# A change to a kernel

A Trainium2 kernel in raw Bass. Each change is traced through the code before it is run; then its result is given, and at the end why.

## The inputs

From the reference program:

~~~python
kernel_name = 'mk_cond_resid_d4_seqx_r4_03d825'
~~~

The reference program's inputs, by name, type and shape:

~~~text
x: float32 [64, 64, 512]
itok_B_1_198: int32 [64]
itok_B_0_7: int32 [64]
itok_B_0_6: int32 [64]
itok_B_0_3: int32 [64]
L0_cond_weights: float32 [200, 64, 64]
L1_cond_weights: float32 [8, 64, 64]
L2_cond_W: float32 [512, 512]
L2_cond_A: float32 [8, 16, 512]
L2_cond_Bm: float32 [8, 512, 16]
L2_cond_scalings: float32 [8]
L3_cond_W_base: float32 [512, 512]
L3_cond_Wt: float32 [512, 512]
L3_cond_A: float32 [4, 16, 512]
L3_cond_B_w: float32 [4, 512, 16]
L3_cond_Wp: float32 [512, 512]
L3_cond_scaling: float32 [4]
~~~

## The kernel

This version passes the check below.

~~~python
from contextlib import ExitStack
import concourse.bass as bass
from concourse import mybir
F32 = mybir.dt.float32
F32R = mybir.dt.float32r
I32 = mybir.dt.int32
ALU = mybir.AluOpType
ACT = mybir.ActivationFunctionType
ET = mybir.EngineType
NP = 32
KC = 4
NX = 4
NS = 4
NTA = 4
NV = 8
NM = 4
NY = 4
NO = 3
NU = 2
WARM = 4
QB = 4
A3T, A2T, B2T, B3T, A2N = 0, 256, 768, 1280, 1536
WA_COLS = 2048
ID, MB, AM, SC2, SC3 = 0, 128, 130, 138, 139
CC_COLS = 140
def build(nc, xT, wa, cc, w2, wbt, wt, wpt, w0t, w1, ivec, ireg, out):
    vd = nc.dram_tensor("v_table", (384, 512), F32).ap()
    with ExitStack() as ctx:
        def sb(name, shape, dt=F32):
            return ctx.enter_context(nc.sbuf_tensor(name, shape, dt))
        X = sb("X", [128, NX, 2, KC, 128])
        XS = sb("XS", [128, NS, KC, 256], F32R)
        FH = sb("FH", [128, KC, 512], F32R)
        FL = sb("FL", [128, KC, 512], F32R)
        TA2 = sb("TA2", [128, 8, 8, 16], F32R)
        TA3 = sb("TA3", [128, 8, 4, 8, 16], F32R)
        TAP = sb("TAP", [128, NTA, 8, 64], F32R)
        VP = sb("VP", [128, NV, 512], F32R)
        G3S = VP[:, :, :].rearrange("p (k h) n -> p k h n", h=2)
        W0G = sb("W0G", [128, 2 * QB, 64])
        BD0 = sb("BD0", [128, 2 * QB, 128])
        BD1 = sb("BD1", [128, 2 * QB, 128])
        W1I = sb("W1I", [128, 8, 64])
        MS = sb("MS", [128, NM, 2, 128], F32R)
        YS = sb("YS", [128, NY, 2, 512], F32R)
        W2S = YS
        OUT = sb("OUT", [128, NO, 2, 512])
        WPT = OUT[:, 0:2, :, :].rearrange("p a b n -> p (a b) n")
        B2S = sb("B2S", [128, KC, 2, 128], F32R)
        CU = sb("CU", [128, NU, 256])
        DU = sb("DU", [128, NU, 256])
        UU = sb("UU", [128, NU, 128])
        US = sb("US", [128, NU, 2, 128], F32R)
        WA = sb("WA", [128, WA_COLS])
        CC = sb("CC", [128, CC_COLS])
        W2 = sb("W2", [128, KC, 512])
        G3 = sb("G3", [128, KC, 512])
        WT = sb("WT", [128, KC, 512])
        W1R = sb("W1R", [128, 8, 64])
        PT = sb("PT", [128, KC, 64])
        IDR = sb("IDR", [128, 64], F32R)
        AMS = sb("AMS", [128, 8])
        BDM = W1R[:, :, :].rearrange("p a n -> p (a n)")
        BDS = sb("BDS", [128, 2, 512], F32R)
        A2S = sb("A2S", [128, 2, 512], F32R)
        B3S = sb("B3S", [128, KC, 2, 64], F32R)
        WPS = TA3[:, :, :, :, :].rearrange("p a e c r -> p (a e c r)").rearrange(
            "p (k h n) -> p k h n", k=KC, h=2)
        PTS = VP[:, 6, :].rearrange("p (k h n) -> p k h n", k=KC, h=2)
        BS = VP[:, 7, :]
        T3 = sb("T3", [128, 2, 512])
        WTS = XS[:, :, :, :].rearrange("p s c n -> p (s c n)").rearrange(
            "p (k h n) -> p k h n", k=KC, h=2)
        A3S = TAP[:, 0, :, :].rearrange("p (k h) n -> p k h n", h=2)
        V2S = sb("V2S", [128, 2, 512], F32R)
        V3S = sb("V3S", [64, 2, 512], F32R)
        IV = sb("IV", [128, 66], I32)
        IX = sb("IX", [128, 64], I32)
        IR = sb("IR", [1, 192], I32)
        bank = {n: ctx.enter_context(nc.psum_tensor(n, [128, 512], F32))
                for n in ("Y0", "Y1", "Y2", "Z0", "Z1", "U0", "U1", "M")}
        PTB, BASEB, BPB = bank["U0"], bank["U0"], bank["M"]
        PPB, V3B, V2B = bank["U1"], bank["U1"], bank["Y2"]
        A3B = [bank[n] for n in ("M", "Z1", "U1", "Z0")]
        FB = [bank[n] for n in ("Y0", "Y1", "Z0", "Z1")]
        LASTB = [bank[f"Y{(NP - 3) % 3}"], bank[f"Y{(NP - 2) % 3}"]]
        def sem(name):
            return ctx.enter_context(nc.semaphore(name))
        done = {e: sem(f"s_{e}") for e in ("pe", "act", "dve", "pool")}
        place = {e: {} for e in done}
        steps = {e: [] for e in done}
        s_in = {n: sem(f"s_{n}") for n in ("ix", "cc", "wa", "wt", "wpt", "w1")}
        s_w2 = [sem(f"s_w2{k}") for k in range(KC)]
        s_wbt = [sem(f"s_wbt{k}") for k in range(KC)]
        s_x = [sem(f"s_x{i}") for i in range(NX)]
        s_o = [sem(f"s_o{i}") for i in range(NO)]
        s_v = [sem(f"s_v{i}") for i in range(NV)]
        s_g = [sem(f"s_g{i}") for i in range(2)]
        s_vt = sem("s_vt")
        def step(e, name, fn):
            steps[e].append(fn)
            place[e][name] = len(steps[e])
        def after(eng, e, *name):
            eng.wait_ge(done[e], place[e][name])
        def prod(eng, o, pairs):
            for n, (l, r) in enumerate(pairs):
                last = eng.matmul(o, l, r, start=(n == 0), stop=(n == len(pairs) - 1))
            return last
        def twice(ap, n=64):
            return ap.rearrange("p (o n) -> p o n", o=1).broadcast_to([128, 2, n])
        def wa_k(at, n, k):
            return WA[:, at + n * k:at + n * (k + 1)]
        def pe_warm(eng):
            after(eng, "pool", "zero")
            z = BD0[:, 0:4, :].rearrange("p a n -> p (a n)")
            for _ in range(WARM):
                last = eng.matmul(bank["Y2"][:, 0:256], BD0[:, 0, :], z[:, 0:256], start=True, stop=True)
            return last
        def pe_f(k, l, r):
            def f(eng):
                if (l, r) == (0, 0):
                    after(eng, "act", "w2h", k)
                    after(eng, "dve" if k == 0 else "act", "g3h", k)
                elif r:
                    after(eng, "dve" if k == 0 else "pool", "g3l", k)
                else:
                    after(eng, "pool" if k == 0 else "dve", "w2l", k)
                for c in range(KC):
                    t = slice(128 * c, 128 * c + 128)
                    last = eng.matmul(FB[c][:, :], W2S[:, k, l, t], G3S[:, k, r, :],
                                      start=(k == 0 and l + r == 0), stop=(k == KC - 1 and r == 1))
                return last
            return f
        def pe_v2(eng):
            after(eng, "dve", "b2l")
            return prod(eng, V2B[:, :], [(B2S[:, k, l, :], G3S[:, k, r, :])
                                         for k in range(KC) for l, r in ((0, 0), (0, 1), (1, 0))])
        def pe_p(eng):
            after(eng, "dve", "a3tl")
            for k in range(KC):
                after(eng, "dve", "wtl", k)
                for r in range(2):
                    last = eng.matmul(PPB[:, :], A3S[:, k, :, :].rearrange("p h n -> p (h n)"), WTS[:, k, r, :],
                                      start=(k + r == 0), stop=(k + r == KC))
            return last
        def pe_pt(eng):
            after(eng, "act", "pc")
            after(eng, "dve", "idr")
            for c in range(KC):
                last = eng.matmul(PTB[:, 128 * c:128 * c + 128], T3[:, 0, 128 * c:128 * c + 128],
                                  twice(IDR[:, :].bitcast(F32)), start=True, stop=True)
            return last
        def pe_v3(eng):
            after(eng, "dve", "b3l")
            after(eng, "act", "pc")
            for k in range(KC):
                after(eng, "dve", "wpl", k)
                for r in range(2):
                    last = eng.matmul(V3B[:, :], B3S[:, k, :, :].rearrange("p h n -> p (h n)"), WPS[:, k, r, :],
                                      start=(k + r == 0), stop=(k + r == KC))
            return last
        def pe_bp(eng):
            after(eng, "act", "pt")
            return prod(eng, BPB[:, 0:128], [(wa_k(B2T, 128, k), twice(PT[:, k, :])) for k in range(KC)])
        def pe_base(eng):
            after(eng, "act", "pt")
            after(eng, "dve", "ptl")
            for k in range(KC):
                for r in range(2):
                    last = eng.matmul(BASEB[:, :], PTS[:, k, :, :].rearrange("p h n -> p (h n)"), W2S[:, k, r, :],
                                      start=(k + r == 0), stop=(k + r == KC))
            return last
        def pe_a3(k):
            def f(eng):
                after(eng, "act", "bsh")
                after(eng, "dve", "bsl")
                after(eng, "dve", "idr")
                after(eng, "dve", "a2nl")
                after(eng, "dve", "bdl")
                if k == 1:
                    after(eng, "dve", "fl", 3)
                if k == 2:
                    after(eng, "dve", "v3d")
                if k == 3:
                    after(eng, "dve", "fl", 2)
                t = slice(128 * k, 128 * k + 128)
                repeat = IDR[:, :].rearrange("p (o n) -> p o n", o=1).broadcast_to([128, 8, 64])
                return prod(eng, A3B[k][:, :], [(BS[:, t], repeat)] +
                            [(A2S[:, l, t], BDS[:, r, :]) for l, r in ((0, 0), (0, 1), (1, 0))])
            return f
        def pe_m(i):
            def f(eng):
                after(eng, "pool", "bd", i // QB)
                if i == 0:
                    after(eng, "dve", "a3l", 0)
                else:
                    after(eng, "dve", "ml", i - 1)
                s = i % (2 * QB)
                return eng.matmul(bank["M"][:, 0:128], BD0[:, s, :], BD1[:, s, :], start=True, stop=True)
            return f
        def pe_lr1(i):
            def f(eng):
                after(eng, "dve", "xl", i)
                after(eng, "dve", "tap", i)
                if i == 0:
                    after(eng, "dve", "bsd")
                elif i == 1:
                    after(eng, "dve", "a3l", 2)
                else:
                    after(eng, "dve", "du", i - 2)
                return prod(eng, bank[f"U{i % 2}"][:, 0:256],
                            [(TAP[:, i % NTA, 2 * k:2 * k + 2, :].rearrange("p h n -> p (h n)"),
                              XS[:, i % NS, k, :]) for k in range(KC)])
            return f
        def pe_main(i):
            def f(eng):
                after(eng, "dve", "xl", i)
                if i < 3:
                    after(eng, "dve", "fl", 3)
                    after(eng, "dve", "v2l")
                else:
                    after(eng, "dve", "yl", i - 3)
                o, s = bank[f"Y{i % 3}"][:, :], i % NS
                for k in range(KC):
                    hi, lo = XS[:, s, k, 0:128], XS[:, s, k, 128:256]
                    eng.matmul(o, hi, FH[:, k, :], start=(k == 0), stop=False)
                    eng.matmul(o, hi, FL[:, k, :], start=False, stop=False)
                    last = eng.matmul(o, lo, FH[:, k, :], start=False, stop=False)
                return last
            return f
        def pe_lr2(i):
            def f(eng):
                o = bank[f"Y{i % 3}"][:, :]
                after(eng, "dve", "ul", i)
                eng.wait_ge(s_v[i % NV], 16 * (i // NV + 1))
                eng.matmul(o, US[:, i % NU, 0, :], VP[:, i % NV, :], start=False, stop=False)
                return eng.matmul(o, US[:, i % NU, 1, :], VP[:, i % NV, :], start=False, stop=True)
            return f
        def pe_left(i):
            def f(eng):
                after(eng, "dve", "yl", i)
                after(eng, "dve", "ml", i)
                if i < 2:
                    after(eng, "dve", "a3l", 3)
                if i >= 2:
                    after(eng, "act", "out", i - 2)
                m, y = MS[:, i % NM, :, :], YS[:, i % NY, :, :]
                return prod(eng, bank[f"Z{i % 2}"][:, :],
                            [(m[:, 0, :], y[:, 0, :]), (m[:, 0, :], y[:, 1, :]), (m[:, 1, :], y[:, 0, :])])
            return f
        def pe_lefth(h):
            def f(eng):
                i = NP - 1
                after(eng, "dve", "yl", i)
                after(eng, "dve", "ml", i)
                m, y = MS[:, i % NM, :, :], YS[:, i % NY, :, 256 * h:256 * h + 256]
                return prod(eng, LASTB[h][:, 0:256],
                            [(m[:, 0, :], y[:, 0, :]), (m[:, 0, :], y[:, 1, :]), (m[:, 1, :], y[:, 0, :])])
            return f
        def act_copy(out_, in_, *waits):
            def f(eng):
                for w in waits:
                    w(eng)
                return eng.activation(out_, in_, ACT.Copy)
            return f
        def w_step(e, *name):
            return lambda eng: after(eng, e, *name)
        def w_sem(s, v):
            return lambda eng: eng.wait_ge(s, v)
        def act_vh(dst, src, scale, *waits):
            def f(eng):
                for w in waits:
                    w(eng)
                return eng.activation(dst, src, ACT.Copy, scale=scale)
            return f
        def act_xh(i):
            def f(eng):
                g = i // 2
                eng.wait_ge(s_x[g % NX], 16 * (g // NX + 1))
                if i < NS:
                    after(eng, "pe", "p")
                if i >= NS:
                    after(eng, "pe", "main", i - NS)
                    after(eng, "pe", "lr1", i - NS)
                return eng.activation(XS[:, i % NS, :, 0:128], X[:, g % NX, i % 2, :, :], ACT.Copy)
            return f
        def act_cu(i):
            def f(eng):
                after(eng, "pe", "lr1", i)
                if i >= NU:
                    after(eng, "dve", "du", i - NU)
                u = bank[f"U{i % 2}"]
                eng.activation(CU[0:64, i % NU, :], u[64:128, 0:256], ACT.Copy)
                return eng.activation(CU[64:128, i % NU, :], u[0:64, 0:256], ACT.Copy)
            return f
        def act_uh(i):
            def f(eng):
                after(eng, "dve", "uu", i)
                if i >= NU:
                    after(eng, "pe", "lr2", i - NU)
                for b in range(2):
                    c = slice(64 * b, 64 * b + 64)
                    last = eng.activation(US[:, i % NU, 0, c], UU[:, i % NU, c], ACT.Copy,
                                          scale=CC[:, MB + b:MB + b + 1])
                return last
            return f
        def act_mh(i):
            def f(eng):
                after(eng, "pe", "m", i)
                if i >= NM:
                    after(eng, "pe", "left", i - NM)
                return eng.activation(MS[:, i % NM, 0, :], bank["M"][:, 0:128], ACT.Copy)
            return f
        def act_yh(i):
            def f(eng):
                after(eng, "pe", "lr2", i)
                if i >= NY:
                    after(eng, "pe", "left", i - NY)
                return eng.activation(YS[:, i % NY, 0, :], bank[f"Y{i % 3}"][:, :], ACT.Copy)
            return f
        def act_out(i):
            def f(eng):
                g = i // 2
                after(eng, "pe", "left", i)
                if g >= NO:
                    eng.wait_ge(s_o[g % NO], 16 * (g // NO))
                return eng.activation(OUT[:, g % NO, i % 2, :], bank[f"Z{i % 2}"][:, :], ACT.Copy)
            return f
        def act_outh(h):
            def f(eng):
                g = NP // 2 - 1
                after(eng, "pe", "lefth", h)
                eng.wait_ge(s_o[g % NO], 16 * (g // NO))
                return eng.activation(OUT[:, g % NO, 1, 256 * h:256 * h + 256],
                                      LASTB[h][:, 0:256], ACT.Copy)
            return f
        def f32(ap):
            return ap.bitcast(F32)
        def minus(dst, src, high, *waits):
            def f(eng):
                for w in waits:
                    w(eng)
                return eng.tensor_tensor(dst, src, f32(high), ALU.subtract)
            return f
        def plus_identity(t, s, k):
            def f(eng):
                eng.wait_ge(s_in["cc"], 16)
                eng.wait_ge(s, 16)
                d = t[:, k, 128 * k:128 * k + 128]
                return eng.tensor_tensor(d, d, CC[:, ID:ID + 128], ALU.add)
            return f
        def dve_idx(eng):
            eng.wait_ge(s_in["ix"], 32)
            eng.tensor_scalar(IX[:, 0:32], IV[:, 0:32], 64.0, None, ALU.mult)
            return eng.tensor_scalar(IX[:, 32:64], IV[:, 32:64], 16.0, None, ALU.mult)
        def dve_idx2(eng):
            after(eng, "dve", "idx")
            for j in range(2):
                t = IX[:, 32 * j:32 * j + 32]
                last = eng.tensor_tensor(t, t, IV[:, 64 + j:65 + j].broadcast_to([128, 32]), ALU.add)
            return last
        def dve_w1(eng):
            eng.wait_ge(s_in["w1"], 32)
            eng.wait_ge(s_in["cc"], 16)
            for h in range(2):
                p = slice(64 * h, 64 * h + 64)
                last = eng.tensor_tensor(W1I[p, :, :], W1R[p, :, :],
                                         CC[p, 64 * h:64 * h + 64].rearrange("p (o n) -> p o n", o=1)
                                         .broadcast_to([64, 8, 64]), ALU.add)
            return last
        def dve_idr(eng):
            return eng.tensor_tensor(IDR[:, :], CC[:, ID:ID + 64], CC[:, ID + 64:ID + 128], ALU.add)
        def dve_ams(eng):
            eng.wait_ge(s_in["cc"], 16)
            return eng.tensor_scalar(AMS[:, :], CC[:, AM:AM + 8], CC[:, SC2:SC2 + 1], None, ALU.mult)
        def dve_bdm(eng):
            after(eng, "pe", "bp")
            after(eng, "dve", "ams")
            return eng.tensor_tensor(BDM[:, :].rearrange("p (a n) -> p a n", a=8),
                                     BPB[:, 0:64].rearrange("p (o n) -> p o n", o=1).broadcast_to([128, 8, 64]),
                                     AMS[:, :].rearrange("p (a o) -> p a o", o=1).broadcast_to([128, 8, 64]),
                                     ALU.mult)
        def ta3(k, h):
            return TA3[:, :, :, 2 * k + h, :].rearrange("p a e r -> p (a e) r")
        def dve_vl(dst, src, scale, high, *waits):
            def f(eng):
                for w in waits:
                    w(eng)
                return eng.scalar_tensor_tensor(out=dst, in0=src, scalar=scale, in1=f32(high),
                                                op0=ALU.mult, op1=ALU.subtract)
            return f
        def dve_xl(i):
            def f(eng):
                after(eng, "act", "xh", i)
                return eng.tensor_tensor(XS[:, i % NS, :, 128:256], X[:, (i // 2) % NX, i % 2, :, :],
                                         f32(XS[:, i % NS, :, 0:128]), ALU.subtract)
            return f
        def dve_tap(i, sel):
            def f(eng):
                if i >= NTA:
                    after(eng, "pe", "lr1", i - NTA)
                if i == 0:
                    after(eng, "dve", "a3l", 3)
                    after(eng, "dve", "a2l")
                for b in range(2):
                    a, e = sel[2 * i + b]
                    c = 32 * b
                    eng.tensor_copy(TAP[:, i % NTA, :, c:c + 16],
                                    TA2[:, bass.DynSlice(a, 1), :, :].rearrange("p o k r -> p (o k) r"))
                    last = eng.tensor_copy(TAP[:, i % NTA, :, c + 16:c + 32],
                                           TA3[:, bass.DynSlice(a, 1), bass.DynSlice(e, 1), :, :]
                                           .rearrange("p o q k r -> p (o q k) r"))
                return last
            return f
        def dve_du(i):
            def f(eng):
                after(eng, "act", "cu", i)
                if i >= NU:
                    after(eng, "dve", "uu", i - NU)
                return eng.tensor_tensor(DU[:, i % NU, :], bank[f"U{i % 2}"][:, 0:256], CU[:, i % NU, :], ALU.add)
            return f
        def dve_uu(i):
            def f(eng):
                after(eng, "dve", "du", i)
                if i >= NU:
                    after(eng, "act", "uh", i - NU)
                    after(eng, "dve", "ul", i - NU)
                d = DU[:, i % NU, :]
                return eng.tensor_tensor(UU[:, i % NU, :], d[:, 0:128], d[:, 128:256], ALU.add)
            return f
        def dve_ul(i):
            def f(eng):
                after(eng, "act", "uh", i)
                for b in range(2):
                    c = slice(64 * b, 64 * b + 64)
                    last = eng.scalar_tensor_tensor(out=US[:, i % NU, 1, c], in0=UU[:, i % NU, c],
                                                    scalar=CC[:, MB + b:MB + b + 1],
                                                    in1=f32(US[:, i % NU, 0, c]), op0=ALU.mult, op1=ALU.subtract)
                return last
            return f
        def dve_out(i):
            def f(eng):
                g = i // 2
                after(eng, "pe", "left", i)
                eng.wait_ge(s_o[g % NO], 16 * (g // NO))
                return eng.tensor_copy(OUT[:, g % NO, i % 2, :], bank[f"Z{i % 2}"][:, :])
            return f
        def dve_ml(i):
            return minus(MS[:, i % NM, 1, :], bank["M"][:, 0:128], MS[:, i % NM, 0, :],
                         w_step("act", "mh", i))
        def dve_yl(i):
            return minus(YS[:, i % NY, 1, :], bank[f"Y{i % 3}"][:, :], YS[:, i % NY, 0, :],
                         w_step("act", "yh", i))
        def pool_zero(eng):
            return eng.memset(BD0[:, :, :], 0.0)
        def pool_zero1(eng):
            return eng.memset(BD1[:, :, :], 0.0)
        def pool_g3l(k):
            if k == 0:
                return minus(W2S[:, 0, 1, :], W2[:, 0, :], W2S[:, 0, 0, :], w_step("act", "w2h", 0))
            return minus(G3S[:, k, 1, :], G3[:, k, :], G3S[:, k, 0, :], w_step("act", "g3h", k))
        def pool_w0(q, least=0, most=QB):
            def f(eng):
                if q == 0:
                    after(eng, "dve", "idx2")
                if q >= 2:
                    after(eng, "pool", "bd", max(q - 2, 1))
                for j in range(least, most):
                    i = QB * q + j
                    eng.indirect_dma_start(out=W0G[:, i % (2 * QB), :], out_offset=None, in_=w0t,
                                           in_offset=bass.IndirectOffsetOnAxis(ap=IX[:, i:i + 1], axis=0)
                                           ).then_inc(s_g[q % 2], 16)
            return f
        def pool_v(i):
            def f(eng):
                after(eng, "pool", "bd", max(i // QB, 1))
                if i == 0:
                    eng.wait_ge(s_vt, 64)
                if i >= NV:
                    after(eng, "pe", "lr2", i - NV)
                elif i >= NV - 2:
                    after(eng, "pe", "a3", KC - 1)
                eng.indirect_dma_start(out=f32(VP[:, i % NV, :]), out_offset=None, in_=vd,
                                       in_offset=bass.IndirectOffsetOnAxis(ap=IX[:, 32 + i:33 + i], axis=0)
                                       ).then_inc(s_v[i % NV], 16)
            return f
        def pool_bd(q, sel):
            def f(eng):
                if q == 0:
                    after(eng, "pe", "warm")
                    after(eng, "pool", "g3l", KC - 1)
                    after(eng, "dve", "w1i")
                    eng.wait_ge(s_in["cc"], 16)
                if q >= 2:
                    after(eng, "pe", "m", QB * (q - 1) - 1)
                for g in range(q, 2 if q < 2 else min(q + 2, NP // QB)):
                    eng.wait_ge(s_g[g % 2], 16 * QB * (g // 2 + 1))
                if q >= 2:
                    for i in range(QB * (q - 1), QB * q):
                        eng.wait_ge(s_v[i % NV], 16 * (i // NV + 1))
                for j in range(QB):
                    i = QB * q + j
                    for b in range(2):
                        p, c = slice(64 * b, 64 * b + 64), slice(64 * b, 64 * b + 64)
                        eng.tensor_copy(BD1[p, i % (2 * QB), c],
                                        W1I[p, bass.DynSlice(sel[2 * i + b], 1), :].rearrange("p o n -> p (o n)"))
                r = slice(QB * (q % 2), QB * (q % 2) + QB)
                for b in range(2):
                    p, c = slice(64 * b, 64 * b + 64), slice(64 * b, 64 * b + 64)
                    last = eng.tensor_tensor(BD0[p, r, c], W0G[p, r, :],
                                             CC[p, 64 * b:64 * b + 64].rearrange("p (o n) -> p o n", o=1)
                                             .broadcast_to([64, QB, 64]), ALU.add)
                return last
            return f
        step("pe", ("warm",), pe_warm)
        for k in range(KC):
            for l, r in ((0, 0), (0, 1), (1, 0)) if k == 0 else ((0, 0), (1, 0), (0, 1)):
                step("pe", ("f", k, l, r), pe_f(k, l, r))
        step("pe", ("p",), pe_p)
        step("pe", ("v2",), pe_v2)
        step("pe", ("pt",), pe_pt)
        step("pe", ("v3",), pe_v3)
        step("pe", ("base",), pe_base)
        step("pe", ("bp",), pe_bp)
        step("pe", ("main", 0), pe_main(0))
        for k in range(KC):
            step("pe", ("a3", k), pe_a3(k))
        fns = {"main": pe_main, "m": pe_m, "lr1": pe_lr1, "lefth": pe_lefth, "lr2": pe_lr2, "left": pe_left}
        order = [("m", 0), ("main", 1), ("lr1", 0), ("lr1", 1), ("main", 2),
                 ("lr2", 0), ("lr2", 1), ("lr1", 2), ("m", 1), ("lr1", 3), ("left", 0)]
        for i in range(3, NP - 1):
            order += [("main", i), ("lr2", i - 1), ("lr1", i + 1), ("m", i - 1), ("left", i - 2)]
        i = NP - 1
        order += [("lr2", i - 1), ("main", i), ("m", i - 1), ("lr2", i), ("left", i - 2), ("m", i),
                  ("left", i - 1), ("lefth", 0), ("lefth", 1)]
        for name, i in order:
            step("pe", (name, i), fns[name](i))
        sc2, sc3 = CC[:, SC2:SC2 + 1], CC[0:64, SC3:SC3 + 1]
        a2v = WA[:, A2T:A2T + 512].rearrange("p (k a r) -> p k a r", k=KC, a=8)
        def act_a2h(eng):
            eng.wait_ge(s_in["wa"], 16)
            for k in range(KC):
                last = eng.activation(TA2[:, :, 2 * k, :], a2v[:, k, :, :], ACT.Copy)
            return last
        def dve_a2l(eng):
            after(eng, "act", "a2h")
            for k in range(KC):
                last = eng.tensor_tensor(TA2[:, :, 2 * k + 1, :], a2v[:, k, :, :], f32(TA2[:, :, 2 * k, :]),
                                         ALU.subtract)
            return last
        b2v = WA[:, B2T:B2T + 512].rearrange("p (k n) -> p k n", k=KC)
        a3v = WA[:, A3T:A3T + 256].rearrange("p (k n) -> p k n", k=KC)
        b3v = WA[:, B3T:B3T + 256].rearrange("p (k n) -> p k n", k=KC)
        a2n = WA[:, A2N:A2N + 512]
        last_f = ("pe", "f", KC - 1, 0, 1)
        step("act", ("w2h", 0), act_copy(W2S[:, 0, 0, :], W2[:, 0, :], w_step("dve", "g2", 0)))
        for k in range(1, KC):
            step("act", ("w2h", k), act_copy(W2S[:, k, 0, :], W2[:, k, :], w_step("dve", "g2", k)))
            step("act", ("g3h", k), act_copy(G3S[:, k, 0, :], G3[:, k, :], w_step("dve", "g3", k)))
        step("act", ("b2h",), act_copy(B2S[:, :, 0, :], b2v, w_sem(s_in["wa"], 16)))
        step("act", ("b3h",), act_copy(B3S[:, :, 0, :], b3v, w_sem(s_in["wa"], 16)))
        step("act", ("a3th",), act_copy(A3S[:, :, 0, :], a3v))
        step("act", ("a2h",), act_a2h)
        for k in range(KC):
            step("act", ("wth", k), act_copy(WTS[:, k, 0, :], WT[:, k, :], w_sem(s_in["wt"], 16)))
        for c in range(KC):
            step("act", ("fh", c), act_copy(FH[:, c, :], FB[c][:, :], w_step(*last_f)))
        step("act", ("pc",), act_copy(T3[:, 0, :], PPB[:, :], w_step("pe", "p")))
        for k in range(KC):
            step("act", ("wph", k), act_copy(WPS[:, k, 0, :], WPT[:, k, :], w_sem(s_in["wpt"], 16)))
        step("act", ("v2h",), act_vh(V2S[:, 0, :], V2B[:, :], sc2, w_step("pe", "v2"), w_sem(s_in["cc"], 16)))
        step("act", ("pth",), act_copy(PTS[:, :, 0, :], PTB[:, :].rearrange("p (k n) -> p k n", k=KC)[:, :, 0:64],
                                       w_step("pe", "pt")))
        step("act", ("pt",), act_copy(PT[:, :, :], PTB[:, :].rearrange("p (k n) -> p k n", k=KC)[:, :, 0:64]))
        step("act", ("xh", 0), act_xh(0))
        step("act", ("a2nh",), act_copy(A2S[:, 0, :], a2n))
        step("act", ("v3c",), act_copy(T3[0:64, 0, :], V3B[64:128, :], w_step("pe", "v3")))
        step("act", ("bsc",), act_copy(T3[64:128, 0, :], BASEB[0:64, :], w_step("pe", "base")))
        step("act", ("bsh",), act_copy(BS[64:128, :], T3[64:128, 1, :], w_step("dve", "bsd")))
        step("act", ("bdh",), act_copy(BDS[:, 0, :], BDM[:, :], w_step("dve", "bdm")))
        step("act", ("v3h",), act_vh(V3S[:, 0, :], T3[0:64, 1, :], sc3, w_step("dve", "v3d")))
        step("act", ("xh", 1), act_xh(1))
        step("act", ("xh", 2), act_xh(2))
        step("act", ("xh", 3), act_xh(3))
        for k in range(KC):
            step("act", ("a3h", k), act_copy(ta3(k, 0), A3B[k][:, :].rearrange("p (c r) -> p c r", r=16),
                                             w_step("pe", "a3", k)))
        fns = {"cu": act_cu, "mh": act_mh, "uh": act_uh, "xh": act_xh, "yh": act_yh, "out": act_out,
               "outh": act_outh}
        order = [("mh", 0), ("cu", 0), ("cu", 1), ("uh", 0), ("uh", 1), ("yh", 0), ("yh", 1),
                 ("cu", 2), ("mh", 1), ("uh", 2), ("xh", 4), ("xh", 5)]
        for i in range(3, NP):
            order += [("cu", i)] + [("mh", i - 2)] * (i > 3) + [("out", i - 3), ("uh", i)]
            order += [("xh", i + 3)] * (i + 3 < NP) + [("yh", i - 1)]
        i = NP - 1
        order += [("mh", i - 1), ("yh", i), ("mh", i), ("out", i - 2), ("outh", 0), ("outh", 1)]
        for name, i in order:
            step("act", (name, i), fns[name](i))
        def g3h0(eng):
            after(eng, "dve", "g3", 0)
            return eng.tensor_copy(G3S[:, 0, 0, :], G3[:, 0, :])
        def bsd(eng):
            after(eng, "act", "bsc")
            return eng.tensor_tensor(T3[64:128, 1, :], BASEB[64:128, :], T3[64:128, 0, :], ALU.add)
        def v3d(eng):
            after(eng, "act", "v3c")
            return eng.tensor_tensor(T3[0:64, 1, :], V3B[0:64, :], T3[0:64, 0, :], ALU.add)
        for k in range(KC):
            step("dve", ("g2", k), plus_identity(W2, s_w2[k], k))
            step("dve", ("g3", k), plus_identity(G3, s_wbt[k], k))
            if k == 0:
                step("dve", ("g3h", 0), g3h0)
                step("dve", ("g3l", 0), minus(G3S[:, 0, 1, :], G3[:, 0, :], G3S[:, 0, 0, :], w_step("dve", "g3h", 0)))
            else:
                step("dve", ("w2l", k), minus(W2S[:, k, 1, :], W2[:, k, :], W2S[:, k, 0, :], w_step("act", "w2h", k)))
            if k == 1:
                step("dve", ("idx",), dve_idx)
                step("dve", ("idx2",), dve_idx2)
        step("dve", ("b2l",), minus(B2S[:, :, 1, :], b2v, B2S[:, :, 0, :], w_step("act", "b2h")))
        step("dve", ("b3l",), minus(B3S[:, :, 1, :], b3v, B3S[:, :, 0, :], w_step("act", "b3h")))
        step("dve", ("ams",), dve_ams)
        step("dve", ("w1i",), dve_w1)
        step("dve", ("idr",), dve_idr)
        step("dve", ("a3tl",), minus(A3S[:, :, 1, :], a3v, A3S[:, :, 0, :], w_step("act", "a3th")))
        for k in range(KC):
            step("dve", ("wtl", k), minus(WTS[:, k, 1, :], WT[:, k, :], WTS[:, k, 0, :], w_step("act", "wth", k)))
        for c in range(KC):
            step("dve", ("fl", c), minus(FL[:, c, :], FB[c][:, :], FH[:, c, :], w_step("act", "fh", c)))
        for k in range(KC):
            step("dve", ("wpl", k), minus(WPS[:, k, 1, :], WPT[:, k, :], WPS[:, k, 0, :], w_step("act", "wph", k)))
        step("dve", ("v2l",), dve_vl(V2S[:, 1, :], V2B[:, :], sc2, V2S[:, 0, :], w_step("act", "v2h")))
        step("dve", ("ptl",), minus(PTS[:, :, 1, :], PT[:, :, :], PTS[:, :, 0, :], w_step("act", "pt")))
        step("dve", ("a2nl",), minus(A2S[:, 1, :], a2n, A2S[:, 0, :], w_step("act", "a2nh")))
        step("dve", ("xl", 0), dve_xl(0))
        step("dve", ("v3d",), v3d)
        step("dve", ("bsd",), bsd)
        step("dve", ("bdm",), dve_bdm)
        step("dve", ("bsl",), minus(BS[0:64, :], T3[64:128, 1, :], BS[64:128, :], w_step("act", "bsh")))
        step("dve", ("bdl",), minus(BDS[:, 1, :], BDM[:, :], BDS[:, 0, :], w_step("act", "bdh")))
        step("dve", ("v3l",), dve_vl(V3S[:, 1, :], T3[0:64, 1, :], sc3, V3S[:, 0, :], w_step("act", "v3h")))
        step("dve", ("a2l",), dve_a2l)
        step("dve", ("xl", 1), dve_xl(1))
        step("dve", ("xl", 2), dve_xl(2))
        step("dve", ("xl", 3), dve_xl(3))
        for k in range(KC):
            step("dve", ("a3l", k), minus(ta3(k, 1), A3B[k][:, :].rearrange("p (c r) -> p c r", r=16),
                                          ta3(k, 0), w_step("act", "a3h", k)))
        selp, seld = {}, {}
        def loads(eng_t, off, count, most):
            return nc.values_load_multi_w_load_instructions(
                IR[0:1, off:off + count], engines=[eng_t], min_val=0, max_val=most,
                skip_runtime_bounds_check_because="rows of the adapter tables, by the reference")[1]
        def load_ae(g):
            def f(eng):
                a = loads(ET.DVE, 64 + 16 * g, 16, 7)
                e = loads(ET.DVE, 128 + 16 * g, 16, 3)
                for b in range(16):
                    seld[16 * g + b] = (a[b], e[b])
            return f
        pre = {("dve", ("ams",)): load_ae(0)}
        fns = {"out": dve_out, "du": dve_du, "uu": dve_uu, "ul": dve_ul, "ml": dve_ml, "xl": dve_xl, "yl": dve_yl,
               "tap": lambda i: dve_tap(i, seld)}
        order = [("tap", 0), ("tap", 1), ("ml", 0), ("du", 0), ("uu", 0), ("du", 1), ("uu", 1), ("ul", 0),
                 ("ul", 1), ("tap", 2), ("tap", 3), ("yl", 0), ("yl", 1),
                 ("du", 2), ("uu", 2), ("ml", 1), ("ul", 2), ("tap", 4), ("xl", 4), ("xl", 5)]
        for i in range(3, NP):
            order += [("du", i), ("uu", i)] + [("ml", i - 2)] * (i > 3)
            order += [("ul", i)] + [("tap", i + 2)] * (i + 2 < NP) + [("xl", i + 3)] * (i + 3 < NP)
            order += [("yl", i - 1)]
        i = NP - 1
        order += [("ml", i - 1), ("yl", i), ("ml", i), ("out", i - 1)]
        for name, i in order:
            if name == "tap" and i and i % 8 == 0:
                pre[("dve", (name, i))] = load_ae(i // 8)
            step("dve", (name, i), fns[name](i))
        def load_w1(g):
            def f(eng):
                for b, v in enumerate(loads(ET.Pool, 32 * g, 32, 7)):
                    selp[32 * g + b] = v
            return f
        pool = [(("zero",), pool_zero), (("zero1",), pool_zero1), (("w2l", 0), pool_g3l(0)), (None, pool_w0(0, 0, 1)),
                (("g3l", 1), pool_g3l(1)), (None, pool_w0(0, 1, 2)), (("g3l", 2), pool_g3l(2)),
                (None, pool_w0(0, 2, 3)), (("g3l", 3), pool_g3l(3)), (None, pool_w0(0, 3, 4)),
                (None, pool_w0(1)), (("bd", 0), pool_bd(0, selp)), (("bd", 1), pool_bd(1, selp))]
        NQ = NP // QB
        for q in range(NQ):
            pool += [(None, pool_v(QB * q + j)) for j in range(QB)]
            if q + 2 < NQ:
                pool.append((None, pool_w0(q + 2)))
            if 1 <= q < NQ - 1:
                pool.append((("bd", q + 1), pool_bd(q + 1, selp)))
        n = 0
        for name, _ in pool:
            if name is not None:
                n += 1
                place["pool"][name] = n
        def run(e, eng):
            names = {v: k for k, v in place[e].items()}
            for n, fn in enumerate(steps[e]):
                first = pre.get((e, names[n + 1]))
                if first:
                    first(eng)
                fn(eng).then_inc(done[e], 1)
        block = ctx.enter_context(nc.Block())
        @block.sync
        def _(eng):
            for k in range(KC):
                eng.dma_start(W2[:, k, :], w2[:, k, :]).then_inc(s_w2[k], 16)
                eng.dma_start(G3[:, k, :], wbt[:, k, :]).then_inc(s_wbt[k], 16)
                if k == 0:
                    eng.dma_start(CC[:, :], cc).then_inc(s_in["cc"], 16)
                if k == 1:
                    eng.dma_start(IV[:, :], ivec).then_inc(s_in["ix"], 16)
                    eng.dma_start(IR[:, :], ireg).then_inc(s_in["ix"], 16)
            eng.dma_start(WA[:, :], wa).then_inc(s_in["wa"], 16)
            for h in range(2):
                eng.dma_start(W1R[64 * h:64 * h + 64, :, :], w1).then_inc(s_in["w1"], 16)
            eng.dma_start(WT[:, :, :], wt).then_inc(s_in["wt"], 16)
            def load_x(g):
                if g >= NX:
                    after(eng, "dve", "xl", 2 * (g - NX) + 1)
                eng.dma_start(X[:, g % NX, :, :, :], xT[g]).then_inc(s_x[g % NX], 16)
            def store(g):
                if g >= NP // 2 - 2:
                    for i in (2 * g, 2 * g + 1):
                        for h in range(2 if i == NP - 1 else 1):
                            if i == NP - 1:
                                after(eng, "act", "outh", h)
                                c = slice(256 * h, 256 * h + 256)
                            else:
                                after(eng, "dve" if i == NP - 2 else "act", "out", i)
                                c = slice(0, 512)
                            eng.dma_start(out[128 * i:128 * i + 128, c], OUT[:, g % NO, i % 2, c]
                                          ).then_inc(s_o[g % NO], 16)
                    return
                after(eng, "act", "out", 2 * g + 1)
                eng.dma_start(out[256 * g:256 * g + 256, :].rearrange("(j p) n -> p j n", p=128),
                              OUT[:, g % NO, :, :]).then_inc(s_o[g % NO], 16)
            load_x(0)
            eng.dma_start(WPT[:, :, :], wpt).then_inc(s_in["wpt"], 16)
            load_x(1)
            after(eng, "dve", "v2l")
            for h in range(2):
                eng.dma_start(vd[192 * h:192 * h + 128, :], f32(V2S[:, h, :])).then_inc(s_vt, 16)
            after(eng, "dve", "v3l")
            for h in range(2):
                eng.dma_start(vd[192 * h + 128:192 * h + 192, :], f32(V3S[:, h, :])).then_inc(s_vt, 16)
            for g in range(2, NX):
                load_x(g)
            for g in range(NP // 2):
                if g + NX < NP // 2:
                    load_x(g + NX)
                store(g)
            for s in range(NO):
                parts = [2 if g == NP // 2 - 2 else 3 if g == NP // 2 - 1 else 1 for g in range(s, NP // 2, NO)]
                eng.wait_ge(s_o[s], 16 * sum(parts))
        @block.tensor
        def _(eng):
            run("pe", eng)
        @block.scalar
        def _(eng):
            run("act", eng)
        @block.vector
        def _(eng):
            run("dve", eng)
        @block.gpsimd
        def _(eng):
            for name, fn in pool:
                if name is not None and name[0] == "bd" and name[1] % 4 == 0:
                    eng.wait_ge(s_in["ix"], 32)
                    load_w1(name[1] // 4)(eng)
                last = fn(eng)
                if name is not None:
                    last.then_inc(done["pool"], 1)
def kernel(x, itok_B_1_198, itok_B_0_7, itok_B_0_6, itok_B_0_3, L0_cond_weights, L1_cond_weights,
           L2_cond_W, L2_cond_A, L2_cond_Bm, L2_cond_scalings, L3_cond_W_base, L3_cond_Wt, L3_cond_A,
           L3_cond_B_w, L3_cond_Wp, L3_cond_scaling):
    import numpy as np
    import concourse.bacc as bacc
    from concourse.bass_utils import run_bass_kernel_spmd
    f = lambda a: np.asarray(a)
    x = f(x)
    i0, i1, ia, ie = (f(a) for a in (itok_B_1_198, itok_B_0_7, itok_B_0_6, itok_B_0_3))
    def chunks(m):
        n = m.shape[1]
        return m.reshape(4, 128, n).transpose(1, 0, 2).reshape(128, 4 * n)
    a2, b2, a3, b3 = f(L2_cond_A), f(L2_cond_Bm), f(L3_cond_A), f(L3_cond_B_w)
    wa = np.concatenate([
        chunks(a3.transpose(2, 0, 1).reshape(512, 64)),
        chunks(a2.transpose(2, 0, 1).reshape(512, 128)),
        chunks(b2.transpose(1, 0, 2).reshape(512, 128)),
        chunks(b3.transpose(1, 0, 2).reshape(512, 64)),
        a2.reshape(128, 512)], axis=1)
    p = np.arange(128)
    masks = ((p // 32) % 2)[:, None] == np.arange(2)[None, :]
    am = (p // 16)[:, None] == np.arange(8)[None, :]
    sc2 = np.repeat(f(L2_cond_scalings), 16)[:, None]
    sc3 = np.concatenate([np.repeat(f(L3_cond_scaling), 16)] * 2)[:, None]
    cc = np.concatenate([np.eye(128, dtype=np.float32), masks.astype(np.float32), am.astype(np.float32),
                         sc2, sc3], axis=1)
    xT = x.reshape(4096, 512).T.reshape(4, 128, 16, 2, 128).transpose(2, 1, 3, 0, 4)
    layer = (p // 16) % 2
    icon = np.stack([p % 64, (p // 64) * 192 + layer * 128 + p % 16], axis=1).astype(np.int32)
    ivec = np.concatenate([
        np.repeat(i0.reshape(32, 2).T, 64, axis=0),
        np.stack([np.repeat(np.stack([ia.reshape(32, 2).T, ie.reshape(32, 2).T], axis=1), 16, axis=1)] * 2)
        .reshape(128, 32),
        icon], axis=1)
    ireg = np.concatenate([i1, ia, ie])[None, :]
    arrays = {
        "xT": xT, "wa": wa, "cc": cc,
        "w2": chunks(f(L2_cond_W)), "wbt": chunks(f(L3_cond_W_base).T),
        "wt": chunks(f(L3_cond_Wt)), "wpt": chunks(f(L3_cond_Wp).T),
        "w0t": f(L0_cond_weights).transpose(0, 2, 1).reshape(12800, 64),
        "w1": f(L1_cond_weights).transpose(1, 0, 2),
        "ivec": ivec, "ireg": ireg,
    }
    arrays = {n: np.ascontiguousarray(a) for n, a in arrays.items()}
    nc = bacc.Bacc("TRN2", target_bir_lowering=False, num_devices=1)
    ap = {n: nc.dram_tensor(n, a.shape, mybir.dt.from_np(a.dtype), kind="ExternalInput").ap()
          for n, a in arrays.items()}
    out = nc.dram_tensor("out", (64, 64, 512), F32, kind="ExternalOutput").ap()
    for n in ("w2", "wbt", "wt", "wpt"):
        ap[n] = ap[n].rearrange("p (k n) -> p k n", k=4)
    build(nc, **ap, out=out.rearrange("b c t -> (b c) t"))
    r = run_bass_kernel_spmd(nc, [arrays], core_ids=[0])
    return r.results[0]["out"]
~~~

## The check

Each version is built for the chip and then run in the instruction-level simulator with its race detector on. The run must end, and the outputs must be finite and agree with the reference within bounds. A version can fail by a data race, a semaphore race, a deadlock, NaN or inf, wrong values, a read of memory that it has not written, or a refusal by the build. The simulator fills memory that was never written with NaN and refuses most reads of bytes that still belong to an earlier tile. The race detector takes semaphore waits and drains, with what follows from them, as order. Queue order serves between TensorE's matmuls and transposes, except in the row-tile case below; on another engine it does not order a compute instruction's write after an earlier compute instruction's read, whatever the distance. It also counts as data races, when nothing orders them, two engines on one PSUM bank and 32-partition quadrant, reads included; two matmuls from different row tiles of one tiling mode into one bank and quadrant; and two Pool instructions in which different Q7 cores both read or both write the same 16 partitions, the cores being counted from each operand's start partition. A wait on an engine's compute instruction covers its earlier compute instructions. Most reads of SBUF or PSUM bytes last written under another tensor's name are refused, padding included.

## Change 1, to the kernel above

~~~diff
--- before.py
+++ after.py
@@ -18,6 +18,7 @@
 NO = 3
 NU = 2
 WARM = 4
+XL_POOL = (1, 2, 3)
 QB = 4
 A3T, A2T, B2T, B3T, A2N = 0, 256, 768, 1280, 1536
 WA_COLS = 2048
@@ -138,7 +139,7 @@
         def pe_p(eng):
             after(eng, "dve", "a3tl")
             for k in range(KC):
-                after(eng, "dve", "wtl", k)
+                after(eng, "pool" if k == 3 else "dve", "wtl", k)
                 for r in range(2):
                     last = eng.matmul(PPB[:, :], A3S[:, k, :, :].rearrange("p h n -> p (h n)"), WTS[:, k, r, :],
                                       start=(k + r == 0), stop=(k + r == KC))
@@ -153,11 +154,11 @@
         def pe_v3(eng):
             after(eng, "dve", "b3l")
             after(eng, "act", "pc")
-            for k in range(KC):
-                after(eng, "dve", "wpl", k)
+            for k in (0, 2, 3, 1):
+                after(eng, "pool" if k == 1 else "dve", "wpl", k)
                 for r in range(2):
                     last = eng.matmul(V3B[:, :], B3S[:, k, :, :].rearrange("p h n -> p (h n)"), WPS[:, k, r, :],
-                                      start=(k + r == 0), stop=(k + r == KC))
+                                      start=(k + r == 0), stop=(k == 1 and r == 1))
             return last
         def pe_bp(eng):
             after(eng, "act", "pt")
@@ -200,7 +201,7 @@
             return f
         def pe_lr1(i):
             def f(eng):
-                after(eng, "dve", "xl", i)
+                after(eng, "pool" if i in XL_POOL else "dve", "xl", i)
                 after(eng, "dve", "tap", i)
                 if i == 0:
                     after(eng, "dve", "bsd")
@@ -214,7 +215,7 @@
             return f
         def pe_main(i):
             def f(eng):
-                after(eng, "dve", "xl", i)
+                after(eng, "pool" if i in XL_POOL else "dve", "xl", i)
                 if i < 3:
                     after(eng, "dve", "fl", 3)
                     after(eng, "dve", "v2l")
@@ -575,11 +576,11 @@
         step("act", ("xh", 0), act_xh(0))
         step("act", ("a2nh",), act_copy(A2S[:, 0, :], a2n))
         step("act", ("v3c",), act_copy(T3[0:64, 0, :], V3B[64:128, :], w_step("pe", "v3")))
+        step("act", ("xh", 1), act_xh(1))
         step("act", ("bsc",), act_copy(T3[64:128, 0, :], BASEB[0:64, :], w_step("pe", "base")))
         step("act", ("bsh",), act_copy(BS[64:128, :], T3[64:128, 1, :], w_step("dve", "bsd")))
         step("act", ("bdh",), act_copy(BDS[:, 0, :], BDM[:, :], w_step("dve", "bdm")))
         step("act", ("v3h",), act_vh(V3S[:, 0, :], T3[0:64, 1, :], sc3, w_step("dve", "v3d")))
-        step("act", ("xh", 1), act_xh(1))
         step("act", ("xh", 2), act_xh(2))
         step("act", ("xh", 3), act_xh(3))
         for k in range(KC):
@@ -622,11 +623,11 @@
         step("dve", ("w1i",), dve_w1)
         step("dve", ("idr",), dve_idr)
         step("dve", ("a3tl",), minus(A3S[:, :, 1, :], a3v, A3S[:, :, 0, :], w_step("act", "a3th")))
-        for k in range(KC):
+        for k in range(KC - 1):
             step("dve", ("wtl", k), minus(WTS[:, k, 1, :], WT[:, k, :], WTS[:, k, 0, :], w_step("act", "wth", k)))
         for c in range(KC):
             step("dve", ("fl", c), minus(FL[:, c, :], FB[c][:, :], FH[:, c, :], w_step("act", "fh", c)))
-        for k in range(KC):
+        for k in (0, 2, 3):
             step("dve", ("wpl", k), minus(WPS[:, k, 1, :], WPT[:, k, :], WPS[:, k, 0, :], w_step("act", "wph", k)))
         step("dve", ("v2l",), dve_vl(V2S[:, 1, :], V2B[:, :], sc2, V2S[:, 0, :], w_step("act", "v2h")))
         step("dve", ("ptl",), minus(PTS[:, :, 1, :], PT[:, :, :], PTS[:, :, 0, :], w_step("act", "pt")))
@@ -639,9 +640,6 @@
         step("dve", ("bdl",), minus(BDS[:, 1, :], BDM[:, :], BDS[:, 0, :], w_step("act", "bdh")))
         step("dve", ("v3l",), dve_vl(V3S[:, 1, :], T3[0:64, 1, :], sc3, V3S[:, 0, :], w_step("act", "v3h")))
         step("dve", ("a2l",), dve_a2l)
-        step("dve", ("xl", 1), dve_xl(1))
-        step("dve", ("xl", 2), dve_xl(2))
-        step("dve", ("xl", 3), dve_xl(3))
         for k in range(KC):
             step("dve", ("a3l", k), minus(ta3(k, 1), A3B[k][:, :].rearrange("p (c r) -> p c r", r=16),
                                           ta3(k, 0), w_step("act", "a3h", k)))
@@ -681,7 +679,12 @@
         pool = [(("zero",), pool_zero), (("zero1",), pool_zero1), (("w2l", 0), pool_g3l(0)), (None, pool_w0(0, 0, 1)),
                 (("g3l", 1), pool_g3l(1)), (None, pool_w0(0, 1, 2)), (("g3l", 2), pool_g3l(2)),
                 (None, pool_w0(0, 2, 3)), (("g3l", 3), pool_g3l(3)), (None, pool_w0(0, 3, 4)),
-                (None, pool_w0(1)), (("bd", 0), pool_bd(0, selp)), (("bd", 1), pool_bd(1, selp))]
+                (None, pool_w0(1, 0, 1)),
+                (("wtl", 3), minus(WTS[:, 3, 1, :], WT[:, 3, :], WTS[:, 3, 0, :], w_step("act", "wth", 3))),
+                (None, pool_w0(1, 1)),
+                (("wpl", 1), minus(WPS[:, 1, 1, :], WPT[:, 1, :], WPS[:, 1, 0, :], w_step("act", "wph", 1))),
+                (("bd", 0), pool_bd(0, selp))] + [(("xl", i), dve_xl(i)) for i in XL_POOL] + [
+                (("bd", 1), pool_bd(1, selp))]
         NQ = NP // QB
         for q in range(NQ):
             pool += [(None, pool_v(QB * q + j)) for j in range(QB)]
@@ -718,7 +721,8 @@
             eng.dma_start(WT[:, :, :], wt).then_inc(s_in["wt"], 16)
             def load_x(g):
                 if g >= NX:
-                    after(eng, "dve", "xl", 2 * (g - NX) + 1)
+                    for i in (2 * (g - NX), 2 * (g - NX) + 1):
+                        after(eng, "pool" if i in XL_POOL else "dve", "xl", i)
                 eng.dma_start(X[:, g % NX, :, :, :], xT[g]).then_inc(s_x[g % NX], 16)
             def store(g):
                 if g >= NP // 2 - 2:
~~~

### Trace

1. Hunks, in order.
- `XL_POOL = (1, 2, 3)`: new constant.
- `pe_p`: `wtl 3` is awaited on `done["pool"]`; WTS aliases XS.
- `pe_v3`: k order 0, 2, 3, 1, `wpl 1` awaited on Pool, new stop flag; bank U1; WPS aliases TA3.
- `pe_lr1`, `pe_main`: `xl` 1..3 awaited on Pool.
- ACT: `xh 1` moves from behind `v3h` to behind `v3c`; writes `XS[:, 1, :, 0:128]`.
- DVE: loses `wtl 3`, `wpl 1`, `xl 1..3`.
- Pool: gains these five; `pool_w0(1)` is split; `s_g[1]`.
- `load_x`: waits on both readers of an X slot.

2. Names. `place["pool"]` becomes zero 1, zero1 2, w2l0 3, g3l1..3 4-6, wtl3 7, wpl1 8, bd0 9, xl1..3 10-12, bd1 13, bd2 14. Lookups run inside the block functions, after the table is filled. No wait on `dve wtl 3`, `dve wpl 1` or `dve xl 1..3` remains. `load_w1` still fires at bd 0 and bd 4.

3. Legality. The five Pool instructions are `tensor_tensor` on WT, WPT, X, WTS, WPS, XS: SBUF only, 128 partitions from partition 0. The Trainium skill (GPSIMD Engine Reference) bars PSUM only for such operands and gives core k partitions 16k..16k+15; none of the five touches PSUM or crosses cores. The `[64:128]` operands of `pool_bd` touch BD0, BD1, W1I, W0G and CC, which the new instructions never access.

4. `pe_p` and `wtl 3`. `WTS[:, 3]` is XS slot 3. ACT `wth 3` waits `s_in["wt"]` and writes the high half; Pool waits `act wth 3`; PE waits `pool wtl 3` before k = 3. Does XS get overwritten too early? `act_xh` for `i < NS` has `after(eng, "pe", "p")`, and Pool `xl i` waits `act xh i`. Closed.

5. `pe_v3`. `start=(k + r == 0)` is true only on the first matmul, k = 0, r = 0. The Trainium skill (PSUM) gives the last flag no effect on the data; here it sits on the final matmul, k = 1, r = 1. The sum has the same eight terms. `wpl 1` follows `wph 1`, which waits `s_in["wpt"]`. Later writers of TA3 are `a3h k` and, waiting for it, `a3l k`; `a3h k` is after `pe a3 k`, which comes after `v3`, which waited `pool wpl 1`. WPT is `OUT[:, 0:2]`; its next writer `act out 0` waits `pe left 0`, also behind `v3`. Pool's read of WPT is covered by that chain.

6. Gathers. `pool_w0(1, 0, 1)` issues i = 4 and `pool_w0(1, 1)` issues i = 5, 6, 7: four increments of 16 on `s_g[1]`, 64 in total. `bd 0` waits `s_g[0] >= 64` and `s_g[1] >= 64`, the full counts, with all eight issued earlier on the queue. IX: the `idx2` wait of the q = 0 calls holds the Pool queue before these issue.

7. Cycles? Pool `wtl 3` needs ACT `wth 3`, which follows `w2h`, `g3h`, `b2h`, `a2h`; these need DVE `g2`, `g3` and DMAs only. `wpl 1` needs `wph 1`, behind `fh` (PE `f`, needing Pool `g3l 3`, earlier) and `pc` (PE `p`, needing `wtl 3`, earlier). `xl 1` needs `xh 1`, behind `v3c` (PE `v3`, needing `wpl 1`) and `s_x[0]`. `xl 2` needs `s_x[1]`, from `load_x(1)`, issued before sync waits on `v2l`; `xh 2` follows `v3h`, `bdh`, `bsh`, which need PE `v3`, `base`, `bp` and DVE only. PE: `a3 0..3` need nothing new from Pool; `m 0` needs `bd 0` (9); `main 1`, `lr1 1` need 10; `main 2` needs 11; `lr2 0` needs `pool_v(0)`, behind `bd 1`, whose waits are `s_g[1]` and the queue. All Pool steps 10-12 depend on ACT steps placed before `a3h`. No cycle forms.

8. Moved `xh 1`. It waits `s_x[0] >= 16` and `pe p`; the earlier writers of slot 1 (`wth 1`, DVE `wtl 1`) are covered by `pe p`. The waits it no longer inherits (`base`, `bsd`, `bdm`, `v3d`) concern no XS or X bytes.

9. X refill. g = 4: waits DVE `xl 0`, Pool `xl 1`; g = 5: Pool `xl 2`, `xl 3`; g = 6: DVE `xl 4`, `xl 5`; g = 15: DVE `xl 22`, `xl 23`. Each `xl i` waited `xh i`, so the ACT reads of X and the wait on `s_x` at 16 precede the refill that raises it to 32.

10. XS reuse. `xh 5` waits `pe main 1` and `lr1 1`, both of which waited Pool `xl 1`, so Pool's read of the high half is done. DVE `xl 5` writes the low half after `xh 5`. Slot 2 (`xh 6`: `main 2`, `lr1 2`) and slot 3 (`xh 7`: `main 3`, `lr1 3`) close the same way.

11. Orders lost with the removed waits. `main 1` used to wait `dve xl 1`, which covered DVE steps up to `a2l`. It writes bank Y1 = `FB[1]`; `after dve fl 3` covers `fh 1` and `fl 1`. `main 2` writes Y2 = V2B; `after dve v2l` covers `v2h`. `lr1 1` on U1 keeps `tap 1` and `a3l 2`; PE `a3 0` earlier waits `bdl`, and `a3 2` waits `v3d`. `lr1 2`, `lr1 3` keep `tap` and `du`. `main 3` keeps `yl 0`.
On DVE, the removed waits were `wth 3`, `wph 1`, `xh 1..3`. `fl 0` waits `fh 0`, later than `wth 3` on ACT; `wpl 2` waits `wph 2`; `a3l 0` waits `a3h 0`, later than `xh 3`. Nothing is uncovered.

12. Did `pe_p` rely on `dve wtl 3` for PSUM? U1 = PPB has no earlier user, and `wtl 2` still covers DVE's slots 0..2. `pe_v3` waits `wpl` 0, 2, 3 on DVE one by one; U1 is free through `act pc`. `pt` writes U0 after `pc` and `idr`, unchanged. `base` reads W2S and PTS under unchanged waits.

13. Pool neighbours. `bd 1` moves later only; `pool_v(i)` waits `bd max(i // QB, 1)` by name, now 13. `pool_v(0)` writes VP slot 0, part of G3S, read last by PE `v2`; `s_vt >= 64` follows `dve v3l`, hence `v3`, hence `v2`. `xl 1..3` touch separate XS slots; `xl 3` writes bytes Pool wrote in `wtl 3`, ordered by `xh 3` after `pe p` after `wtl 3`. All alias bytes stay under their one tensor name (XS, TA3, OUT). No buffer grows.

14. Weighing. No race, cycle, illegal operand or changed sum was found. The riskiest new access is Pool's read of X slot 0 in `xl 1` against the refill `load_x(4)`, closed by `after(eng, "pool" if i in XL_POOL else "dve", "xl", i)` over both i. Next is `xl 3` over WTS bytes, closed by `after(eng, "pe", "p")` in `act_xh`. The version is expected to pass.

Verdict before the run: it passes the check (chance of passing: 88 in 100).

### Result

The version failed with a data race.

~~~text
RaceCondition: Serialization hazard (Pool instruction with Q7 core 4 reading SBUF partitions 64-79 then Pool instruction with Q7 core 0 reading SBUF partitions 64-79): the earlier instruction is Pool instruction #21 and engine Pool is only synchronized with Pool instructions through #17 when the current instruction issues; two Q7 cores both reading, or both writing, the same 16 SBUF partitions at the same time can corrupt data and hang the Pool engine (seen on trn2 hardware). Make the Pool engine wait for the earlier instruction's completion before it issues the current one.
Earlier instruction:
I-4247 :  PL TensorTensor wait:S[s_act]>=22 out=[dt.float32r@TA3_set+1536:[[4096, 128], [1, 512]]] in=[dt.float32@OUT_set+512:[[3072, 128], [1, 512]], dt.float32@TA3_set+1024:[[4096, 128], [1, 512]]] op=AluOpType.subtract  update:S[s_pool]++1
Current instruction:
I-4327 :  PL TensorCopy out=[dt.float32@BD1_set+65600:[[1024, 64], [1, 64]]] in=[dt.float32@W1I_set:R[Pool_tmp_4334][[512, 64], [1, 64]]] 
~~~

## Trying a fix

Instruction #21, I-4247, is `wpl 1`: a 128-partition subtract from OUT into TA3, in which core 4 reads partitions 64-79. I-4327 is the `TensorCopy` in `pool_bd(0)` from `W1I` at partition 64; cores count from there, so core 0 reads 64-79. `wpl 1` waits `wph 1`, behind `pc` and `pe p`, which covers `wtl 3`; three gathers and #21 follow, so #17 is `wtl 3`. `bd 0` still awaits only `g3l 3`; placing `wpl 1` before it set the fault off. A repair can make `bd 0` await `wpl 1`. The same slip sits at both other changes of alignment: the `bd 0` to `xl 1` step and the `xl 3` to `bd 1` step. Waits at these three boundaries keep every moved operation on Pool. Step 3 wrongly cleared this by asking about shared tensors instead of shared partitions.

~~~diff
--- before.py
+++ after.py
@@ -394,4 +394,6 @@
             def f(eng):
                 after(eng, "act", "xh", i)
+                if i in XL_POOL:
+                    after(eng, "pool", "bd", 0)
                 return eng.tensor_tensor(XS[:, i % NS, :, 128:256], X[:, (i // 2) % NX, i % 2, :, :],
                                          f32(XS[:, i % NS, :, 0:128]), ALU.subtract)
@@ -490,9 +492,11 @@
                 if q == 0:
                     after(eng, "pe", "warm")
-                    after(eng, "pool", "g3l", KC - 1)
+                    after(eng, "pool", "wpl", 1)
                     after(eng, "dve", "w1i")
                     eng.wait_ge(s_in["cc"], 16)
                 if q >= 2:
                     after(eng, "pe", "m", QB * (q - 1) - 1)
+                if q == 1:
+                    after(eng, "pool", "xl", XL_POOL[-1])
                 for g in range(q, 2 if q < 2 else min(q + 2, NP // QB)):
                     eng.wait_ge(s_g[g % 2], 16 * QB * (g // 2 + 1))
~~~

The Pool counts awaited are 8 before `bd 0`, 9 before each moved `xl`, and 12 before `bd 1`. Each names an instruction earlier on the same queue, so no cycle forms, and each covers the instructions before it. Gathers are already awaited through `s_g` before `bd 0`, and `pool_v` awaits `bd 1`. No buffer or increment changes. The remaining risk is another ordering fault hidden behind the first report. Chance of passing: 91 in 100.

The patched version passed the check.

The run confirms that the three added waits together satisfy the check; none was tested alone, and the patched version was not run on a chip. The patch cures the fault: the waits order the Pool instructions themselves. Only the one in `xl 1` matters among the three `xl`, since `xl 2` and `xl 3` find `bd 0` already awaited. Given up is overlap between Pool neighbours at three boundaries; all five moved operations stay on Pool.

## Why change 1 failed

The check's text gives the rule: two Pool instructions that nothing orders race if different Q7 cores both read, or both write, the same 16 partitions in them, with cores counted from each operand's start partition, whatever the tensors. Before the change, `after(eng, "pool", "g3l", KC - 1)` named the last full-width Pool compute instruction before `bd 0`, and no full-width compute stood between `bd 0` and `bd 1`. The Trainium skill (GPSIMD Engine Reference) agrees that consecutive Pool instructions are no barrier.

The trace in hindsight. Step 3 went wrong in what it drew from a true sentence: "The `[64:128]` operands of `pool_bd` touch BD0, BD1, W1I, W0G and CC, which the new instructions never access." It assumed that a Pool clash needs shared bytes, and never asked which cores serve a `[64:128]` operand. Core k has partitions 16k to 16k+15 only when the operand starts at partition 0.

The printed code gave a sign: `after(eng, "pool", "g3l", KC - 1)` in `pool_bd` names an instruction that shares no tensor with `bd 0`. The wait also covers `zero1`, which writes BD1, but a wait on `zero1` would do for that; naming the later `g3l 3` marks it as a fence against the last full-width Pool compute instruction. Step 2 listed g3l1..3 at 4-6, wtl3 at 7, wpl1 at 8 and bd0 at 9, so a wait at 6 stops short of both new ones. The chain through `pe p` in step 7 covers `wtl 3`, and `wpl 1` stays open.

Step 13 repeated the error: it compared shared bytes, never paired `wpl 1` with `bd 0`, and "`bd 1` moves later only" missed `xl 1..3` between two `bd` steps with no wait on Pool at either end. The patched version adds those waits. Step 14's "No race" is false. Steps 2 and 6 hold.

To carry over. When an instruction moves onto Pool beside instructions whose operands start at another partition, pair it with its Pool neighbours by partition and core, reads with reads and writes with writes, and not by tensor alone. Check that some wait orders each clashing pair, with the neighbours before it and with those after it.
